# A change to a kernel

A Trainium2 kernel in raw Bass. Each change is traced through the code before it is run; then its result is given, and at the end why.

## The inputs

The reference program's inputs, by name, type and shape:

~~~text
x: float32 [32, 128, 128]
ctx_1024: float32 [32, 128, 128]
L0_attn_ddlerp_w: float32 [128, 128]
L0_attn_mix_r: float32 [128]
L0_attn_mix_k: float32 [128]
L0_attn_mix_v: float32 [128]
L0_attn_mix_g: float32 [128]
L0_attn_mix_w: float32 [128]
L0_attn_r_w: float32 [128, 128]
L0_attn_k_w: float32 [128, 128]
L0_attn_v_w: float32 [128, 128]
L0_attn_g_w: float32 [128, 128]
L0_attn_w_w: float32 [128, 128]
L0_attn_out_w: float32 [128, 128]
L0_attn_gn_weight: float32 [128]
L0_attn_gn_bias: float32 [128]
L0_xattn_wq_w: float32 [128, 1024]
L0_xattn_wq_b: float32 [1024]
L0_xattn_wk_w: float32 [128, 1024]
L0_xattn_wk_b: float32 [1024]
L0_xattn_wv_w: float32 [128, 1024]
L0_xattn_wv_b: float32 [1024]
L0_xattn_mk: float32 [1, 128, 1024]
L0_xattn_mv: float32 [1, 128, 1024]
L0_xattn_wo_w: float32 [1024, 128]
L0_xattn_wo_b: float32 [128]
L0_ffn_router_w: float32 [8, 128]
L0_ffn_w1: float32 [8, 512, 128]
L0_ffn_b1: float32 [8, 512]
L0_ffn_w2: float32 [8, 128, 512]
L0_ffn_b2: float32 [8, 128]
L1_attn_mask: int32 [2, 256]
L1_attn_Wq: float32 [128, 128]
L1_attn_Wk: float32 [128, 128]
L1_attn_Wv: float32 [128, 128]
L1_attn_gq: float32 [8]
L1_attn_bq: float32 [8]
L1_attn_gk: float32 [8]
L1_attn_bk: float32 [8]
L1_attn_Wo: float32 [128, 128]
L1_attn_bo: float32 [128]
L1_xattn_W_proj: float32 [128, 128]
L1_xattn_b_proj: float32 [128]
L1_ffn_weight: float32 [128, 128]
L1_ffn_bias: float32 [128]
L1_ffn_delta_w: float32 [128, 4]
L1_ffn_delta_act: float32 [1]
~~~

## The kernel

This version passes the check below. Parts that the changes do not touch are left out, as marked.

~~~python
from contextlib import ExitStack
import concourse.bass as bass
from concourse import mybir
F32 = mybir.dt.float32
F32R = mybir.dt.float32r
BF16 = mybir.dt.bfloat16
U32 = mybir.dt.uint32
I32 = mybir.dt.int32
ALU = mybir.AluOpType
ACT = mybir.ActivationFunctionType
AX = mybir.AxisListType
D = 128
T = 128
SEQS = 32
GS = 4
GROUPS = SEQS // GS
N = GS * T
H = 16
DH = D // H
DK = 64
MEM = 128
KEYS = T + MEM
E = 8
F = 512
# ... lines 25 to 44 left out
SLOTS = 16
UNITS = SLOTS * GROUPS
LAG_PT, LAG_PV, LAG_OT = 2, 3, 4
BANK7 = {"norm": -45, "dd": -44, "v": -36, "r": -35, "k": -33, "w": -32, "g": -24, "o": -15, "og": -11, "out": -9,
         "xt": -7, "cxt": 26, "lg": 27, "cum": 30}
FIRST, LAST = -53, UNITS + 25
HOMES = 6
BLOCKS = [("self", 0), ("self", 1)]
for _g in range(GROUPS - 2):
    BLOCKS += [("local", _g), ("self", _g + 2)]
BLOCKS += [("local", GROUPS - 2), ("local", GROUPS - 1)]
SELF_AT = [8 * BLOCKS.index(("self", _g)) for _g in range(GROUPS)]
LOCAL_AT = [8 * BLOCKS.index(("local", _g)) for _g in range(GROUPS)]
UNITS_H = 8 * len(BLOCKS)
SELF = {"load": -44, **{f"gather{k}": 2 * k - 48 for k in range(2 * GS)},
# ... lines 60 to 82 stand in the diff
FIRST_GATHER = 37
SECOND_GATHER = (44, 52, 60, 68)
FRONT = {**{f"sum{b}": at for b, at in enumerate((40, 41, 43, 45))}, "stat0": 44, "stat1": 46, "pow": 48, "nm": 48, "xn0": 48,
         "xn1": 49, "bias": 53,
         "square": 54, "reduce": 56, "guess": 57, "inv0": 57, "inv1": 58, "inv2": 59, "norm0": 60, "norm1": 61}
SECOND_SUMS = {0: 49, 1: 57, 2: 65, 3: TILES + 1}
SECOND_STATS = {58: [0, 1], 66: [2], TILES + 1: [3]}
# ... lines 90 to 96 stand in the diff
LOCAL_EDGE = {**LOCAL, **{f"{name}{b}": at + 2 * b for b in range(GS)
                          for name, at in (("e_stat", -6), ("e_nm", -5), ("v", -2))},
              "e0": -4, "e1": -2, "e2": 0, "e3": 2, "ft_eps0": 15, "ft_nm0": 16}
BANK7_H = ("dxt", "qk0", "qk1", "v", "kt", "qt", "e0", "e1", "e2", "e3", "ft", "fmm")
MIDDLE = (("qk0", 1), ("qt", 1), ("kt", 3))
FIRST_H, LAST_H = -2, UNITS_H + 21
def group_at(slot, offset):
    g, r = divmod(slot - offset, SLOTS)
    return g if r == 0 and 0 <= g < GROUPS else None
def self_at(slot, name):
    for g, start in enumerate(SELF_AT):
        offset = SELF[name]
        if g and slot == SELF_BY_SLOT.get(g, {}).get(name, None if offset is None else start + offset):
            return g
    return None
def local_at(slot, name):
    for g, start in enumerate(LOCAL_AT):
        if slot == start + (LOCAL_EDGE if g in (0, GROUPS - 2, GROUPS - 1) else LOCAL)[name]:
            return g
    return None
# ... lines 117 to 126 left out
def chain_at(slot, name):
    for c, (g, lo, hi) in enumerate(CHAINS):
# ... lines 129 to 147 left out
SEMS = (
# ... lines 149 to 161 left out
    "h7", "h7_read", "in_ctk0", "in_ctk1",
    "in_kt0", "in_kt1", "st_o0", "st_o1",
    "d_cmb", "d_mv", "d_ve", "d_rs", "d_nm", "d_xn", "d_xb", "d_sq", "d_v", "d_gs", "d_inv", "d_qkn", "in_sd0", "in_sd1", "in_se",
# ... lines 165 to 167 left out
    "h_s", "h_max", "h_t", "h_q2", "in_q", "h_st", "h_exp", "h_sel", "h_pv", "h_ot", "h_back", "h_on", "h_tr", "h_oth",
    "h_wo", "h_add",
)
def decoder(nc, d):
    ctx = ExitStack()
    with ctx:
        S = {n: ctx.enter_context(nc.semaphore(n)) for n in SEMS}
# ... lines 175 to 228 left out
        def quantise_parts(eng, dst, src, n, factor, scratch, small):
            nb = n * NB
            v = [t[:, 0:n, :].rearrange("p b (k c) -> p (b k) c", c=BLK) for t in scratch]
            s = src.rearrange("p b (k c) -> p (b k) c", c=BLK)
            o = dst.rearrange("p b (k c) -> p (b k) c", c=BLK)
# ... lines 234 to 254 left out
        def ln_heads(dve, k, seqs, src, mv_sem):
            before = st_steps[0]
            for b in seqs:
                nc.vector.bn_stats(st[:, k, b, :], src[:, b, :]).then_inc(S["ln_st"], 1)
            st_steps[0] += len(seqs)
            for n, b in enumerate(seqs):
# ... lines 261 to 268 left out
        def ln_tails(dve, k, seqs, src, dst, rs_sem, rs_count, done):
            dve.wait_ge(S[rs_sem], rs_count)
            for b in seqs:
                nc.vector.tensor_scalar(dst[:, b, :], src[:, b, :], mvs[:, k, b, 0:1], rstd[:, k, b:b + 1],
# ... lines 273 to 277 left out
        def ln_scale(act, k, b, src, dst, done):
            nc.scalar.activation(dst, src, ACT.Identity, bias=nmr[:, k, b:b + 1], scale=rstd[:, k, b:b + 1])\
# ... lines 280 to 306 left out
        def load(eng, loads, sem):
            with nc.allow_non_contiguous_dma(reason="weights, once"):
                for dst, src in loads:
                    eng.dma_start(dst[tuple(slice(None) for _ in dst.shape)], src).then_inc(S[sem], 16)
        kv_qk = ctx.enter_context(nc.sbuf_tensor("kv_qk", [128, E * F], F32, side="right"))
# ... lines 312 to 314 left out
        r8_w1, qt = [sb_shared(n, E * F) for n in ("r8_w1", "qt")]
        kt_w2 = sb_shared("kt_w2", 8 * (N + MEM))
        mixing = sb_shared("mixing", 11 * N + GS * (T + 1))
        xnC = sb_shared("xnC", N).rearrange("p (b n) -> p b n", b=GS)
        one, num, tile_mine, tile_at = [mixing[:, at:at + n] for at, n in ((1536, ROUNDS * E), (1536 + ROUNDS * E, ROUNDS),
                                                                           (1856, 128), (1984, 1))]
        def gates(dve, g, half_tanh):
            here = slice(GS * g, GS * g + GS)
# ... lines 323 to 330 left out
        def first_phase():
# ... lines 332 to 352 left out
            QT = qt.rearrange("p (c n) -> p c n", n=N)
            KT = kt_w2.rearrange("p (c n) -> p c n", n=N + MEM)
            mkT = KT[:, :, N:N + MEM]
            V = sb1("V", [128, GS, H * DK])
            KV = kv_qk.rearrange("p (j n) -> p j n", n=N)
            R8 = r8_w1.rearrange("p (j n) -> p j n", n=N)
# ... lines 359 to 361 left out
            lerp = mixing[:, 0:3 * N].rearrange("p (k n) -> p k n", n=N)
            th, dif, now_less, r_out, v_out, kk, dec, gs = [mixing[:, k * N:(k + 1) * N] for k in range(3, 11)]
            XS = mixing[:, 11 * N:].rearrange("p (b t) -> p b t", b=GS)
            tT = sb1("tT", [128, N])
# ... lines 366 to 369 left out
            xTb = sb1("xTb", [128, N])
            ctP = sb1("ctP", [128, 2, N])
# ... lines 372 to 386 left out
            def filled(name, g):
                return b7[name, g] + 1
# ... lines 389 to 408 left out
            def rows(g):
                return slice(GS * g, GS * g + GS)
            def unit(i):
                g, u = divmod(i, SLOTS)
# ... lines 413 to 415 left out
            def qk_chunk(s):
                g, k = divmod(s + 8, SLOTS)
                return (g, 2 * (k // 4) + k % 2, k % 4 < 2) if 0 <= g < GROUPS else None
            def v_chunk(s):
                for half, offset in ((0, -5), (1, 3)):
                    for b in range(GS):
                        g = group_at(s, offset + 2 * b)
                        if g is not None:
                            return g, b, half
                return None
            def projected(s):
                for half in range(2):
                    for b in range(GS):
                        g = group_at(s, 8 + 8 * half + 2 * b)
                        if g is not None and (g < GROUPS - 1 or half == 0):
                            return g, b, half
# ... lines 432 to 441 left out
            def sync_program(sp):
                sp.dma_start(x1[:, :, :], d["x"][rows(0)].rearrange("b t c -> t b c")).then_inc(S["in_x1"], 16)
                load(sp, loads_0, "ld_w")
                load(sp, loads_a, "ld_a")
                for s in range(FIRST, LAST):
# ... lines 447 to 452 left out
                    if g is not None:
                        sp.wait_ge(S["b7_read"], filled("v", g))
# ... lines 455 to 458 left out
                    if g is not None:
                        sp.wait_ge(S["b7_read"], filled("r", g))
# ... lines 461 to 474 left out
                    if g is not None:
                        if g:
                            sp.wait_ge(S["b7"], filled("o", g - 1))
# ... lines 478 to 491 left out
                    if g is not None:
# ... lines 493 to 497 left out
                        if g == 0:
                            load(sp, loads_b, "ld_b")
# ... lines 500 to 509 left out
                    if s == UNITS - 24:
# ... lines 511 to 513 left out
                        sp.dma_start(mixing[:, 8 * N:8 * N + E * D], bcast(d["b2"].rearrange("e h -> (e h)"), 0, 128))\
# ... lines 515 to 520 left out
                    for half, after in ((0, UNITS - 8), (1, UNITS)):
                        if s == after:
                            sp.wait_ge(S["b_s"], after)
                            e0, e1 = half * E // 2, (half + 1) * E // 2
# ... lines 525 to 528 left out
            def pool_program(pool):
                nc.gpsimd.memset(zero[:, :], 0.0)
                for s in range(FIRST, LAST + 16):
                    for j in range(DH if s > 0 else 0):
# ... lines 533 to 539 left out
                        if g is not None:
                            pool.wait_ge(S["b_nd"], s)
                            pool.wait_ge(S["b7_read"], filled("k", g))
# ... lines 543 to 567 left out
                    for k in range(2 * GS):
# ... lines 569 to 573 left out
                        if g is not None:
                            halved = g == GROUPS - 1
                            h, b = (k // 2 % 2, k // 4 * 2 + k % 2) if halved else divmod(k, GS)
# ... lines 577 to 584 left out
            def tensor_program(pe):
# ... lines 586 to 599 left out
                def reached(sem, n):
                    if n:
                        pe.wait_ge(S[sem], n)
                def transposed(src):
                    for b in range(GS):
                        m = nc.tensor.transpose(bank7[:, b * T:(b + 1) * T], src[:, b * T:(b + 1) * T], ident[:, :])
# ... lines 606 to 609 left out
                for s in range(FIRST, LAST):
# ... lines 611 to 616 left out
                    if 0 <= s < UNITS:
# ... lines 618 to 622 left out
                        for cc in range(2):
                            for hh in range(2):
                                part, c = slice(64 * hh, 64 * hh + 64), 2 * hq + cc
                                keys = KT[part, c, :].rearrange("p (m k) -> p m k", k=T)[:, b:GS + 1:GS - b, :]
                                m = nc.tensor.matmul(scores(s)[:, hh, cc * KEYS:(cc + 1) * KEYS], QT[part, c, b * T:(b + 1) * T],
                                                     keys, start=True, stop=True)
                        m.then_inc(S["b_s"], 1)
                    i = s - LAG_PT
                    if 0 <= i < UNITS:
# ... lines 632 to 638 left out
                        for kb in range(2):
                            for h in range(4):
                                k = 4 * kb + h
                                for half in range(2):
                                    part = slice(64 * half, 64 * half + 64)
                                    m = nc.tensor.transpose(P[:, 4 + half, 64 * k:64 * k + 64],
# ... lines 645 to 658 left out
                    for k, (name, home) in enumerate((("r", 0), ("v", 1), ("k", 2), ("w", 0))):
# ... lines 660 to 732 left out
                    if chunk:
                        g, c, keys = chunk
                        reached("b_q", n_q)
                        reached("b_k", n_k)
                        if keys:
# ... lines 738 to 741 left out
                        else:
                            pe.wait_ge(S["b7_read"], filled("xt", g))
# ... lines 744 to 747 left out
                    if chunk:
                        g, b, half = chunk
# ... lines 750 to 754 left out
                        nc.tensor.matmul(P[:, 4, :], ctP[:, g % 2, b * T:(b + 1) * T],
                                         wv[:, half * 512:(half + 1) * 512], start=True, stop=True)\
# ... lines 757 to 759 left out
                    if chunk:
                        g, b, half = chunk
# ... lines 762 to 764 left out
                        pe.wait_ge(S["b_ot"], SLOTS * g + 8 * half + 4 + b + 1)
                        for c in range(4):
                            m = nc.tensor.matmul(P[:, 4, 0:128], aoT[:, b, 4 * half + c, :], wo[:, 4 * half + c, :],
# ... lines 768 to 771 left out
                    if 0 <= i < UNITS:
# ... lines 773 to 777 left out
                        for cc in range(2):
                            for kb in range(2):
                                for hh in range(2):
                                    head = 4 * hq + 2 * cc + hh
                                    src = (V[:, b, :] if kb == 0 else mv[:, :])[:, head * DK:(head + 1) * DK]
                                    h = 2 * hh + cc
                                    m = nc.tensor.matmul(P[64 * hh:64 * hh + 64, 6, cc * T:(cc + 1) * T], src,
# ... lines 785 to 789 left out
            def scalar_program(act):
                act.wait_ge(S["su_set"], 2)
                nc.scalar.activation(rs[:, 0, 0:GS], mhalf[:, :], ACT.Tanh)
                def got(name, g):
                    act.wait_ge(S["b7"], filled(name, g))
# ... lines 795 to 802 left out
                for s in range(FIRST, LAST):
# ... lines 804 to 815 left out
                    if 0 <= i < UNITS:
                        if i >= 2:
                            act.wait_ge(S["b_pv"], i - 1)
                        for half in range(2):
                            act.wait_ge(S["b_pt"], 2 * i + half + 1)
                            nc.scalar.copy(ptS[:, i % 2, :].rearrange("p (k q) -> p k q", q=T)[:, :, 64 * half:64 * half + 64],
                                           P[:, 4 + half, :].rearrange("p (k q) -> p k q", q=64)).then_inc(S["b_pts"], 1)
# ... lines 823 to 851 left out
                    if g is not None:
# ... lines 853 to 856 left out
                        act.wait_ge(S["b7_read"], filled("dd", g))
                        nc.scalar.activation(th[:, :], th[:, :], ACT.Tanh, scale=0.5).then_inc(S["a_th"], 1)
                    for name, dst, sem, count in (("r", r_out, "st_r", 16), ("v", v_out, "st_v", 16),
                                                  ("k", kk, "a_kv", DH)):
                        g = group_at(s, BANK7[name])
                        if g is not None:
                            got(name, g)
                            if g:
                                act.wait_ge(S[sem], count * g)
                            nc.scalar.copy(dst[:, :], bank7).then_inc(S["b7_read"], 1)
# ... lines 867 to 880 left out
                    for name, dst in (("o", on), ("xt", xTb[:, :])):
                        g = group_at(s, BANK7[name])
                        if g is not None:
                            got(name, g)
                            nc.scalar.copy(dst, bank7).then_inc(S["b7_read"], 1)
# ... lines 886 to 901 left out
                    if chunk:
                        g, c, keys = chunk
                        if keys:
                            act.wait_ge(S["b_kp"], 8 * g + c + 1)
                            nc.scalar.activation(KT[:, c, 0:N], P[:, 3, :], ACT.Identity, bias=bqk[:, 1, c:c + 1])\
# ... lines 907 to 911 left out
            def setup(dve):
# ... lines 913 to 924 left out
                for k in range(2):
                    spread = wqk[:, k * 128:(k + 1) * 128].rearrange("p (j c a) -> p a j c", j=4, c=DH)
                    nc.vector.tensor_tensor(spread, wD[:, k * 128:(k + 1) * 128].rearrange("p (a j c) -> p a j c", j=4, c=DH),
# ... lines 928 to 941 left out
            def vector_program(dve):
# ... lines 943 to 952 left out
                def last_adds(s, seqs):
                    g = GROUPS - 1
                    for b in seqs:
# ... lines 956 to 969 left out
                for s in range(FIRST, LAST):
                    chunk = v_chunk(s - 1)
                    if chunk:
                        g, b, half = chunk
                        part = slice(half * 512, (half + 1) * 512)
# ... lines 975 to 980 left out
                    if chunk:
                        g, b, half = chunk
# ... lines 983 to 1002 left out
                    if chain:
                        c, g, lo, hi = chain
                        dve.wait_ge(S["b7"], filled("cum", c))
# ... lines 1006 to 1010 left out
                        dve.wait_ge(S["b7_read"], filled("cum", c))
# ... lines 1012 to 1030 left out
                    if g is not None:
                        if g >= 3:
                            dve.wait_ge(S["b7"], filled("xt", g - 3))
                        ln_tails(dve, 0, ALL, x1, xn, "a_rs", g + 1, "a_xn")
                    g = group_at(s, -43)
                    if g is not None:
                        dve.wait_ge(S["b7_read"], filled("norm", g))
# ... lines 1038 to 1051 left out
                    for i, (offset, home) in enumerate(((-39, 0), (-38, 1), (-34, 2), (-33, 0), (-32, 1))):
                        g = group_at(s, offset)
                        if g is not None:
                            dve.wait_ge(S["a_dif"], 3 * g + 3)
                            if i < 3 and g:
                                dve.wait_ge(S["b7"], filled("g", g - 1))
                            elif i >= 3:
                                dve.wait_ge(S["b7"], filled("rv"[i - 3], g))
# ... lines 1060 to 1065 left out
                    if g is not None:
                        dve.wait_ge(S["b7_read"], filled("w", g))
# ... lines 1068 to 1072 left out
                    if g is not None:
                        dve.wait_ge(S["b7_read"], filled("g", g))
# ... lines 1075 to 1077 left out
                    if g is not None:
                        dve.wait_ge(S["b7_read"], filled("o", g))
# ... lines 1080 to 1092 left out
                    if g is not None:
                        dve.wait_ge(S["b7_read"], filled("og", g))
# ... lines 1095 to 1098 left out
                    if g is not None:
                        home = xb[:, g % 3, :, :]
                        dve.wait_ge(S["in_xb"], 16 * g + 16)
                        dve.wait_ge(S["b7"], filled("out", g))
                        nc.vector.tensor_tensor(home, home, b3(bank7), ALU.add).then_inc(S["b7_read"], 1)
                        dve.wait_ge(S["b7_read"], filled("out", g))
# ... lines 1105 to 1107 left out
                    if g is not None:
                        if g + 2 < GROUPS:
                            dve.wait_ge(S["b7"], filled("norm", g + 2))
                        else:
                            dve.wait_ge(S["b7"], filled("xt", g - 1))
# ... lines 1113 to 1131 left out
                    if chain:
                        c, g, lo, hi = chain
                        dve.wait_ge(S["b7_read"], filled("lg", c))
# ... lines 1135 to 1153 left out
                    if chain:
                        c, g, lo, hi = chain
                        here = slice(GS * g + lo, GS * g + hi)
# ... lines 1157 to 1186 left out
                    for j in range(DH):
                        g = group_at(s, -31 + 2 * j)
                        if g is not None and s <= 0:
                            dve.wait_ge(S["b7_read"], filled("k", g))
# ... lines 1191 to 1207 left out
                    if chain:
                        c, g, lo, hi = chain
                        dve.wait_ge(S["b7"], filled("lg", c))
                        nc.vector.tensor_copy(lg[:, lo:hi, :], bank7[:, lo * E:hi * E].rearrange("p (b e) -> p b e", e=E))\
                          .then_inc(S["b7_read"], 1)
                nc.vector.tensor_tensor(mask4[:, :], mask8[:, 0:4], mask8[:, 4:8], ALU.add)
            own.close()
            return sync_program, pool_program, tensor_program, scalar_program, vector_program
        def homes_of_groups():
            def sb_home(name, shape):
                return ctx.enter_context(nc.sbuf_tensor(name, shape, F32))
            return (sb_home("packed", [128, 2, N]), sb_home("qT1", [128, 4, N]), sb_home("kT1", [128, 4, N]), sb_home("vD", [128, 2, GS, H, 32]),
                    sb_home("xh3", [128, HOMES, GS, 128]), sb_home("ya", [128, GS, 128]), sb_home("yb", [128, GS, 128]),
                    sb_home("xnD", [128, GS, 128]), sb_home("xTd", [128, N]), sb_home("qkv", [128, 2, GS, 256]),
                    sb_home("qkq", [128, GS, 256]), sb_home("hn3", [128, 3, 128]))
# ... lines 1223 to 1231 stand in the diff
                return own.enter_context(nc.sbuf_tensor(name, shape, dt))
            w1, w2, b1, b2 = r8_w1, kt_w2[:, 0:E * F], mixing[:, 0:E * D], mixing[:, 8 * N:8 * N + E * D]
            packed, qT1, kT1, vD, xb, ya, yb, xnD, xTd, qkv, qkq, hn3 = homes
            qT0, kT0 = [kv_qk[:, k * 4 * N:(k + 1) * 4 * N].rearrange("p (a n) -> p a n", a=4) for k in range(2)]
            xt = sb2("xt", [128, LOADS, 128])
            xT = sb2("xT", [128, 3, 128])
            w1t = sb2("w1t", [128, 3, F])
            hT = sb2("hT", [128, 3, FC, 128])
            yt = sb2("yt", [128, STORES, 128])
            valid = sb2("valid", [128, ROUNDS, E])
            upto = sb2("upto", [128, ROUNDS * E])
            cand = sb2("cand", [128, 8])
            candi = sb2("candi", [128, 2], I32)
            vals = sb2("vals", [128, 3])
            place_of = [sb2(f"place{k}", [128, 2, SEQS]) for k in range(5)]
# ... lines 1247 to 1255 left out
            front_use = {what: n for n, what in enumerate(FRONT_TURNED[t] for t in sorted(FRONT_TURNED))}
# ... lines 1257 to 1262 left out
            def sync_program(sp):
                sp.wait_ge(S["m_tab"], 1)
                for v in first_and_last(0, BY_SP, mybir.EngineType.SP):
                    sp.dma_start(xs[bass.ds(v, T), :], zero[:, :]).then_inc(S["m_zd"], 16)
                sp.wait_ge(S["m_tab"], 2)
                ins = dict(enumerate(table(mybir.EngineType.SP, 2, 0, ROWS - T)))
                sp.wait_ge(S["m_zd"], 16 * (E + 1))
                sp.wait_ge(S["c_sc"], 16 * 2 * GS * GROUPS)
                for t in range(TILES + LOADS + 2):
                    if t < TILES:
                        if t and t % BATCH == 0:
                            ins.update(enumerate(table(mybir.EngineType.SP, 2, t, ROWS - T), t))
                        if t >= LOADS:
                            sp.wait_ge(S["m_xt"], t - LOADS + 1)
                        sp.dma_start(xt[:, t % LOADS, :], xs[bass.ds(ins.pop(t), T), :])\
                          .then_inc(S[f"in_m{t % LOADS}"], 16)
                    for k, (name, dst) in enumerate((("kt", kT0), ("qt", qT0))):
# ... lines 1280 to 1286 stand in the diff
                          .then_inc(S["m_xb"], 16)
                    k = t - LOADS - 2
                    if k >= 0:
                        sp.wait_ge(S["m_y"], k + 1)
                        sp.dma_start(ys[k * T:(k + 1) * T, :], yt[:, k % STORES, :])\
                          .then_inc(S[f"st_m{k % STORES}"], 16)
            def pool_program(pool):
                def gather(g, k):
                    b, h = divmod(k, 2)
                    rounds = GS if g == 0 else GS * g + b + 1
                    if k == 0 or (g and h == 0):
                        for n in range(STORES):
                            pool.wait_ge(S[f"st_m{n}"], 16 * rounds * E // STORES)
                    if g:
                        pool.wait_ge(S["d_cmb"], 2 * (GS * g - GS + b) + 2)
# ... lines 1302 to 1307 left out
                for t in range(TILES):
                    if t % BATCH == 0:
                        es.update(enumerate(table(mybir.EngineType.Pool, 0, t, (E - 1) * F), t))
# ... lines 1311 to 1313 left out
                    for n, (home_of, value) in enumerate(((vD[:, 0], 0.0), (vD[:, 1], 0.0), (kT0, 1.0), (kT1[:, :, :], 1.0))):
# ... lines 1315 to 1325 left out
                    for b, at in enumerate(SECOND_GATHER):
# ... lines 1327 to 1336 left out
            def tensor_program(pe):
# ... lines 1338 to 1351 left out
                def front(name, b):
# ... lines 1353 to 1367 left out
                    else:
                        pe.wait_ge(S["d_qkn"], 2)
                        at = 128 if name == "kt" else 0
# ... lines 1371 to 1385 left out
                for t in range(TILES + 2):
# ... lines 1387 to 1389 left out
                    if t < TILES:
                        if t % BATCH == 0:
                            es.update(enumerate(table(mybir.EngineType.PE, 0, t, (E - 1) * F), t))
# ... lines 1393 to 1401 left out
            def scalar_program(act):
# ... lines 1403 to 1406 left out
                def front(name, b):
# ... lines 1408 to 1417 left out
                    elif name == "kt":
                        act.wait_ge(S["in_g"], 16 * 16)
                        m = nc.scalar.activation(packed[:, 0, :], bank, ACT.Identity, bias=gbs[:, 3:4], scale=gbs[:, 2:3])
                    else:
                        m = nc.scalar.activation(packed[:, 1, :], bank, ACT.Identity, bias=gbs[:, 1:2], scale=gbs[:, 0:1])
# ... lines 1423 to 1447 left out
            def vector_program(dve):
# ... lines 1449 to 1506 left out
                def sums(g, b):
# ... lines 1508 to 1510 left out
                    for k, (rows_of, gate) in enumerate(((ya, gate_a), (yb, gate_b))):
# ... lines 1512 to 1573 left out
        def third_phase(homes):
# ... lines 1575 to 1577 left out
            packed, qT1, kT1, vD, xb, ya, yb, xnD, xTd, qkv, qkq, hn = homes
            xnE = sb3("xnE", [128, GS, 128])
            packedE = sb3("packedE", [128, N])
            vE = sb3("vE", [128, GS, H, 32])
            kTe = sb3("kTe", [128, 2, 4, N])
            qTd, kTd = [(kv_qk[:, k * 4 * N:(k + 1) * 4 * N].rearrange("p (a n) -> p a n", a=4), other)
                        for k, other in enumerate((qT1, kT1))]
            qTe = sb3("qTe", [128, 4, N])
# ... lines 1586 to 1593 left out
            xfT = sb3("xfT", [128, N])
# ... lines 1595 to 1599 left out
            for s in range(FIRST_H, LAST_H):
                for middle in (True, False):
                    for name in BANK7_H:
                        g = (self_at if name in SELF else local_at)(s, name)
# ... lines 1604 to 1612 left out
            turned = P[:, 6, :]
            def filled(name, g):
                return h7[name, g] + 1
            def rows(g):
                return slice(GS * g, GS * g + GS)
            def home(g):
                return xb[:, g % HOMES, :, :]
            def home_loads(g):
                return 16 * (len(range(g % HOMES, TILES, LOADS)) + 1)
            def key_loads(g):
                return 16 * (4 * GS * (g // 2 + 1) + g % 2)
            def unit(u):
                kind, g = BLOCKS[u // 8]
                return kind == "local", g, (u % 8) // 2, u % 2
            def pass_of(u):
# ... lines 1628 to 1635 stand in the diff
                return 4 * (2 * t + j // 2) + 2 * r + j % 2
            def copied(eng):
                eng.wait_ge(S["in_g"], 16 * 17)
            def sync_program(sp):
                sp.wait_ge(S["m_y"], TILES)
                for k in range(STORES):
                    sp.wait_ge(S[f"st_m{k}"], 16 * len(range(k, TILES, STORES)))
                sp.wait_ge(S["m_pad"], 6)
                sp.dma_start(vE[:, :, :, :], vD[:, 1]).then_inc(S["in_g"], 16)
# ... lines 1645 to 1657 stand in the diff
                            if g:
                                sp.wait_ge(S["h_st"], LOCAL_AT[g - 1] + 2 * b + 2)
# ... lines 1660 to 1666 stand in the diff
                        sp.dma_start(home(g), xres[rows(g)].rearrange("b t c -> t b c"))\
                          .then_inc(S[f"in_m{g % HOMES}"], 16)
                    g = local_at(s, "load")
                    if g is not None:
                        if g >= 2:
                            sp.wait_ge(S["e_vm"], GS * (g - 1))
# ... lines 1673 to 1682 stand in the diff
                    g = local_at(s, "store")
                    if g is not None:
                        sp.wait_ge(S["h7_read"], filled("fmm", g))
                        sp.dma_start(d["out"][rows(g)].rearrange("b t c -> t b c"), home(g))\
                          .then_inc(S[f"st_o{g % 2}"], 16)
                for k in range(2):
                    sp.wait_ge(S[f"st_o{k}"], 16 * (GROUPS // 2))
            def pool_program(pool):
                for s in range(FIRST_H, LAST_H):
                    for k in range(2 * GS):
                        g = self_at(s, f"gather{k}")
                        if g is not None:
                            b, h = divmod(k, 2)
                            at = GS * g + b
                            pool.wait_ge(S["d_cmb"], 2 * (at - GS) + 2)
                            if 0 <= s - 3 < UNITS_H:
                                pool.wait_ge(S["h_st"], s - 2)
                            else:
                                pool.wait_ge(S["h_s"], s + 1)
                            pool.indirect_dma_start((ya, yb)[h][:, b, :], None, ys,
                                                    bass.IndirectOffsetOnAxis(slot_out[:, h, at:at + 1], 0))\
                                .then_inc(S[f"in_ya{b}"], 16)
                    u = s - 3
                    if 0 <= u < UNITS_H:
# ... lines 1707 to 1724 left out
                    for b in range(GS):
                        g = local_at(s, f"e_stat{b}")
                        if g is not None:
                            ln_scalars(pool, 1, b, b + 1, "e_mv", GS * g + b + 1, "e_nm")
                        g = local_at(s, f"v{b}")
# ... lines 1730 to 1741 left out
                    for k in range(2):
                        g = local_at(s, f"ft_eps{k}")
                        if g is not None:
                            ln_scalars(pool, 2, 2 * k, 2 * k + 2, "f_mv", GS * g + 2 * k + 2, "f_nm")
                    g = local_at(s, "ft_bias")
# ... lines 1747 to 1750 left out
            def tensor_program(pe):
                def bank7_free(name, g):
                    if h7[name, g]:
                        pe.wait_ge(S["h7_read"], h7[name, g])
                def turn(bank, src):
                    for b in range(4):
                        m = nc.tensor.transpose(bank[:, b * T:(b + 1) * T], src[:, b, :], ident[:, :])
                    return m
                def operands(s, middle):
# ... lines 1760 to 1764 left out
                    for name, at in (("kt", 128), ("qt", 0)):
# ... lines 1766 to 1770 left out
                    for b in range(GS):
                        g = local_at(s, f"e{b}")
# ... lines 1773 to 1776 left out
                def products(s, middle):
                    for k in range(2):
                        g = self_at(s, f"qk{k}")
                        if g and ((f"qk{k}", g) in MIDDLE) == middle:
                            bank7_free(f"qk{k}", g)
                            pe.wait_ge(S["h7_read"], filled("dxt", g))
# ... lines 1783 to 1787 left out
                def maxima(n):
                    if 0 <= n < UNITS_H // 2:
# ... lines 1790 to 1793 left out
                for s in range(FIRST_H, LAST_H):
                    def score(u, a, k):
                        local, g, b, r = unit(u)
                        q, keys = queries(local, g), kTe[:, g % 2] if local else kTd[g % 2]
                        cols, part = slice(b * T, (b + 1) * T), slice(64 * r + 32 * k, 64 * r + 32 * k + DH)
                        return nc.tensor.matmul(scores[:, k, a, :], q[part, a, cols], keys[part, a, cols], start=False,
                                                stop=(a == 3))
                    def score_turned(u, a, k):
                        local, g, b, r = unit(u)
                        keys = kTe[:, g % 2] if local else kTd[g % 2]
                        cols, part = slice(b * T, (b + 1) * T), slice(64 * r + 32 * k, 64 * r + 32 * k + DH + 1)
                        return nc.tensor.matmul(scoresT[:, k, a, :], keys[part, a, cols], queries(local, g)[part, a, cols],
                                                start=True, stop=True)
                    u = s - 3
                    if 0 <= s < UNITS_H:
                        local, g, b, r = unit(s)
                        if s:
                            pe.wait_ge(S["h_max"], s)
                        else:
                            pe.wait_ge(S["m_fr_read"], len(FRONT_TURNED))
                        for k in range(2):
                            nc.tensor.matmul(P[:, k, :], identb[:, :], bcast(maskb[:, local, :], 1, 4),
                                             start=True, stop=False)
                        if local:
# ... lines 1818 to 1824 stand in the diff
                            pe.wait_ge(S["h_exp"], u)
                    for a in range(4):
                        if 0 <= s < UNITS_H:
                            score(s, a, 0)
                            m = score(s, a, 1)
                            if a == 3:
                                m.then_inc(S["h_s"], 1)
                        if 0 <= u < UNITS_H:
                            score_turned(u, a, 0)
                            m = score_turned(u, a, 1)
                            if a == 3:
                                m.then_inc(S["h_st"], 1)
                    products(s, True)
                    operands(s, True)
                    u = s - 5
                    if 0 <= u < UNITS_H:
# ... lines 1841 to 1844 left out
                        pe.wait_ge(S["h_q2"], min(s, UNITS_H) // 2)
                        if s >= 9:
                            pe.wait_ge(S["h_oth"], min(s - 7, UNITS_H) // 2)
                        if local:
                            pe.wait_ge(S["e_vm"], GS * g + b + 1)
                        elif g:
                            pe.wait_ge(S["h7_read"], filled("v", g))
# ... lines 1852 to 1859 left out
                    if 0 <= u < UNITS_H:
# ... lines 1861 to 1868 left out
                    if 0 <= u < UNITS_H and u % 2:
                        n = pass_of(u)
                        pe.wait_ge(S["h_on"], n + 1)
                        pe.wait_ge(S["h_ot"], min(s - 5, UNITS_H))
# ... lines 1873 to 1876 left out
                    if 0 <= u < UNITS_H and u % 2:
# ... lines 1878 to 1885 left out
                    if g:
                        bank7_free("v", g)
                        pe.wait_ge(S["h7_read"], filled("dxt", g))
# ... lines 1889 to 1893 left out
                    g = local_at(s, "ft")
# ... lines 1895 to 1898 left out
                    g = local_at(s, "fmm")
                    if g is not None:
                        bank7_free("fmm", g)
                        pe.wait_ge(S["h7_read"], filled("ft", g))
                        for b in range(GS):
                            m = nc.tensor.matmul(bank7[:, b * T:(b + 1) * T], xfT[:, b * T:(b + 1) * T], wqT[:, :],
                                                 start=True, stop=True)
                        m.then_inc(S["h7"], 1)
                    if s % 2:
                        maxima(s // 2)
            def scalar_program(act):
                def got(name, g):
                    act.wait_ge(S["h7"], filled(name, g))
                def turned_rows(s, middle):
                    g = self_at(s, "dxt")
                    if g is not None and (("dxt", g) in MIDDLE) == middle:
                        got("dxt", g)
                        nc.scalar.copy(xTd[:, :], bank7).then_inc(S["h7_read"], 1)
                def operands(s, middle):
                    for k, name in enumerate(("kt", "qt")):
# ... lines 1919 to 1925 stand in the diff
                        g = local_at(s, f"e{b}")
                        if g is not None and ((f"e{b}", g) in MIDDLE) == middle:
                            got(f"e{b}", g)
                            if g:
                                act.wait_ge(S["in_se"], local_spread(g - 1, b))
                            cols = slice(b * T, (b + 1) * T)
                            nc.scalar.activation(packedE[:, cols], bank7[:, cols], ACT.Copy, scale=DH ** -0.5)\
                              .then_inc(S["h7_read"], 1)
                def products(s, middle):
                    for k in range(2):
                        g = self_at(s, f"qk{k}")
                        if g and ((f"qk{k}", g) in MIDDLE) == middle:
                            got(f"qk{k}", g)
                            if k == 0 and g > 2:
                                act.wait_ge(S["h7"], filled("qt", g - 2))
                            elif k == 0 and g == 2:
                                act.wait_ge(S["m_fr"], len(FRONT_TURNED))
                            nc.scalar.copy(qkv[:, g % 2, 2 * k:2 * k + 2, :].rearrange("p b n -> p (b n)"), bank7)\
                              .then_inc(S["h7_read"], 1)
                for s in range(FIRST_H, LAST_H):
                    if s == 0:
# ... lines 1947 to 1949 left out
                        nc.scalar.copy(kTe[:, 0, :, :].rearrange("p a n -> p (a n)"),
                                       mask4[:, 1:2].to_broadcast([128, 4 * N])).then_inc(S["m_pad"], 1)
                    n = s // 2 - 1
                    if s % 2 == 0 and 0 <= n < UNITS_H // 2:
                        local, g, b, r = unit(2 * n)
                        act.wait_ge(S["h_t"], n + 1)
                        if n:
                            act.wait_ge(S["in_q"], 16 * n)
                        nc.scalar.copy(mxT[:, :], mx_bank).then_inc(S["h_q2"], 1)
                        act.wait_ge(S["h_q2"], n + 1)
                        act.dma_start(queries(local, g)[DH:128:32, :, b * T:(b + 1) * T],
                                      mxT[:, :]).then_inc(S["in_q"], 16)
                    turned_rows(s, True)
                    u = s - 3
                    if 0 <= u < UNITS_H:
# ... lines 1965 to 1971 left out
                    if 0 <= u < UNITS_H and u % 2:
# ... lines 1973 to 1978 left out
                    if 0 <= u < UNITS_H:
# ... lines 1980 to 1987 left out
                    if g:
                        got("v", g)
                        if g >= 2:
                            act.wait_ge(S["h_pv"], SELF_AT[g - 2] + 8)
                        else:
                            copied(act)
                        nc.scalar.copy(vD[:, g % 2, :, :, 0:DH], bank7.rearrange("p (b h c) -> p b h c", b=GS, c=DH))\
                          .then_inc(S["h7_read"], 1)
                    operands(s, False)
                    g = local_at(s, "ft")
                    if g is not None:
                        got("ft", g)
                        nc.scalar.copy(xfT[:, :], bank7).then_inc(S["h7_read"], 1)
                    g = self_at(s, "square")
                    if g is not None:
                        act.wait_ge(S["h7_read"], filled("qk1", g))
# ... lines 2004 to 2010 left out
                    for b in range(GS):
                        g = local_at(s, f"e_nm{b}")
                        if g is not None:
                            act.wait_ge(S["e_nm"], GS * g + b + 1)
                            if g:
                                act.wait_ge(S["h7"], filled(f"e{b}", g - 1))
                            ln_scale(act, 1, b, home(g)[:, b, :].rearrange("p (a j c) -> p a j c", a=4, j=4),
                                     xnE[:, b, :].rearrange("p (j c a) -> p a j c", j=4, c=DH), "e_xn")
                    for k in range(2):
                        g = self_at(s, f"xn{k}")
                        if g is not None:
                            act.wait_ge(S["d_nm"], g + 1)
                            if g >= 2:
                                act.wait_ge(S["h7"], filled("dxt", g - 1))
                            for b in (2 * k, 2 * k + 1):
                                ln_scale(act, 0, b, home(g)[:, b, :], xnD[:, b, :], "d_xn")
                    for k in range(2):
                        g = local_at(s, f"ft_nm{k}")
                        if g is not None:
                            act.wait_ge(S["f_nm"], 2 * g + k + 1)
                            if g:
                                act.wait_ge(S["h7"], filled("ft", g - 1))
                            for b in (2 * k, 2 * k + 1):
                                ln_scale(act, 2, b, home(g)[:, b, :], xf[:, b, :], "f_xn")
            def vector_program(dve):
# ... lines 2036 to 2039 left out
                for s in range(FIRST_H, LAST_H):
                    if 0 <= s < UNITS_H:
# ... lines 2042 to 2049 left out
                    if 0 <= u < UNITS_H and u % 2:
# ... lines 2051 to 2075 left out
                    for b in range(GS):
                        g = local_at(s, f"e_stat{b}")
# ... lines 2078 to 2081 left out
                    for b in range(GS):
                        g = local_at(s, f"ft_stat{b}")
# ... lines 2084 to 2087 left out
                    for b in range(GS):
                        g = self_at(s, f"sum{b}")
                        if g is not None:
# ... lines 2091 to 2094 left out
                            for k, (rows_of, gate) in enumerate(((ya, gate_a), (yb, gate_b))):
# ... lines 2096 to 2106 left out
                    for k in range(4):
                        g = local_at(s, f"quant{k}")
# ... lines 2109 to 2114 left out
                    g = local_at(s, "sum")
                    if g is not None:
                        dve.wait_ge(S["f_yb"], g + 1)
                        dve.wait_ge(S["h7"], filled("fmm", g))
                        nc.vector.tensor_tensor(home(g), home(g), b3(bank7), ALU.add).then_inc(S["h7_read"], 1)
                    u = s - 8
                    if 0 <= u < UNITS_H and u % 2:
# ... lines 2122 to 2164 left out
def kernel(**inputs):
# ... lines 2166 to 2203 left out
    for name in ("scr_r", "scr_v"):
        d[name] = nc.dram_tensor(name, (128, N), F32, kind="Internal").ap()
# ... lines 2206 to 2208 left out
~~~

## The check

Each version is built for the chip and then run in the instruction-level simulator with its race detector on. The run must end, and the outputs must be finite and agree with the reference within bounds. A version can fail by a data race, a semaphore race, a deadlock, NaN or inf, wrong values, a read of memory that it has not written, or a refusal by the build. The simulator fills memory that was never written with NaN and refuses most reads of bytes that still belong to an earlier tile.

## Change 1, to the kernel above

~~~diff
--- before.py
+++ after.py
@@ -60,23 +60,23 @@
         "sum0": -40, "sum1": -38, "sum2": -30, "sum3": -29, "stat0": -28, "stat1": -27, "nm": -26, "xn0": -26, "xn1": -26,
         "dxt": -25, "bias": -25, "qk0": -23, "qk1": -22, "square": -21, "v": -19, "reduce": -20,
         "guess": -19, "inv0": -18, "inv1": -16, "norm0": -14, "norm1": -13,
-        "kt": -12, "qt": -11}
+        "kt": -12, "qt": -11, "spread0": -11, "spread1": -9, "spread2": -7, "spread3": -5}
 SELF_BY_SLOT = {
     1: {"load": None, **{f"gather{k}": None for k in range(2 * GS)},
         "sum0": None, "sum1": None, "sum2": None, "sum3": None, "stat0": None, "stat1": -2, "nm": -1, "xn0": -1, "xn1": -1,
         "dxt": 1, "bias": 7, "qk0": 2, "qk1": 2, "square": 2, "v": 7,
         "reduce": 3, "guess": 3, "inv0": 4, "inv1": 4, "norm0": 5, "norm1": 5,
-        "kt": 5, "qt": 6},
+        "kt": 5, "qt": 6, "spread0": 6, "spread1": 7, "spread2": 8, "spread3": 9},
     2: {**{f"gather{k}": k // 2 for k in range(2 * GS)},
         "sum0": 2, "sum1": 2, "sum2": 6, "sum3": 7, "stat0": 8, "stat1": 8, "nm": 9, "xn0": 9, "xn1": 10,
         "dxt": 11, "bias": 11, "qk0": 13, "qk1": 15, "square": 15, "v": 17, "reduce": 16,
         "guess": 17, "inv0": 18, "inv1": 19, "norm0": 20, "norm1": 20,
-        "kt": 21, "qt": 22},
+        "kt": 21, "qt": 22, "spread0": 22, "spread1": 23, "spread2": 25, "spread3": 26},
     3: {**{f"gather{k}": 9 + k for k in range(2 * GS)},
         "sum0": 12, "sum1": 14, "sum2": 19, "sum3": 20, "stat0": 14, "stat1": 20, "nm": 21, "xn0": 21, "xn1": 22,
         "dxt": 23, "bias": 23, "qk0": 24, "qk1": 25, "square": 27, "v": 27, "reduce": 28, "guess": 29,
         "inv0": 30, "inv1": 31, "norm0": 32, "norm1": 33,
-        "kt": 34, "qt": 35},
+        "kt": 34, "qt": 35, "spread0": 35, "spread1": 37, "spread2": 39, "spread3": 41},
     4: {**{f"gather{k}": 17 + k for k in range(2 * GS)}, "sum0": 23, "sum1": 24, "stat0": 29},
     5: {"sum0": 35, "sum1": 40},
 }
@@ -90,7 +90,7 @@
 FRONT_TURNED = {51: ("dx", 0), 52: ("qk", 0), 53: ("qk", 1), 54: ("v", 0),
                 62: ("kt", 0), 63: ("qt", 0)}
 FRONT_SPREAD = 69
-LOCAL = {"load": -10, "e_stat0": -8, "e_stat1": -4, "e_stat2": -2, "e_stat3": 0, "e_nm0": -7, "e_nm1": -3, "e_nm2": -1,
+LOCAL = {"load": -10, **{f"keys{b}": 2 * b - 9 for b in range(GS)}, "e_stat0": -8, "e_stat1": -4, "e_stat2": -2, "e_stat3": 0, "e_nm0": -7, "e_nm1": -3, "e_nm2": -1,
          "e_nm3": 1, "e0": -6, "e1": -2, "e2": 0, "e3": 4, "v0": -3, "v1": -1, "v2": 1, "v3": 3,
          **{f"ft_stat{b}": 10 + 2 * b for b in range(GS)}, "ft_eps0": 12, "ft_nm0": 13, "ft_eps1": 16, "ft_nm1": 17,
          "quant0": 18, "quant1": 20, "quant2": 21, "quant3": 23, "ft_bias": 19, "ft": 24, "fmm": 25, "sum": 25, "store": 26}
@@ -1223,9 +1223,11 @@
         def normed(qkv, g, k, y3):
             x = qkv[:, g % 2, 2 * k:2 * k + 2, :].rearrange("p b (j c a) -> p (b j) c a", c=DH, a=4)
             nc.vector.tensor_tensor(x, x, bcast(y3[:, 16 * k:16 * k + 16, :], 2, DH), ALU.mult).then_inc(S["d_qkn"], 1)
-        def spread_heads(sp, dst, src, cols, sem):
-            for j in range(4):
-                sp.dma_start(dst[32 * j:32 * j + DH, :, cols], src[32 * j:32 * j + 32, cols]).then_inc(S[sem], 16)
+        def spread_heads(sp, dst, src, seqs, sem):
+            for b in seqs:
+                cols = slice(b * T, (b + 1) * T)
+                for j in range(4):
+                    sp.dma_start(dst[32 * j:32 * j + DH, :, cols], src[32 * j:32 * j + 32, cols]).then_inc(S[sem], 16)
         def second_phase(homes):
             own = ExitStack()
             def sb2(name, shape, dt=F32):
@@ -1280,7 +1282,7 @@
                         if t == FRONT_SPREAD + k:
                             sp.wait_ge(S["m_fr_read"], front_use[name, 0] + 1)
                             sp.wait_ge(S["m_pad"], PADS)
-                            spread_heads(sp, dst, packed[:, k, :], slice(0, N), "in_sd0")
+                            spread_heads(sp, dst, packed[:, k, :], range(GS), "in_sd0")
                     g, other_tile = divmod(t - BATCH - 2, 4)
                     if 0 <= g < HOMES and not other_tile:
                         sp.dma_start(xb[:, g, :, :], xres[GS * g:GS * g + GS].rearrange("b t c -> t b c"))\
@@ -1628,8 +1630,10 @@
                 return u // 2
             def queries(local, g):
                 return qTe if local else qTd[g % 2]
-            def self_spread(g):
-                return 16 * 8 * (g // 2 + 1)
+            def self_spread(g, b):
+                return 16 * 8 * (GS * (g // 2) + (b // 2 + 1) * 2)
+            def turned_maxima(s):
+                return 16 * min(s // 2, UNITS_H // 2)
             def local_spread(g, b):
                 return 16 * 4 * (GS * g + b + 1)
             def head_at(r, t, j):
@@ -1645,13 +1649,18 @@
                 sp.wait_ge(S["m_pad"], 7)
                 sp.dma_start(kTe[:, 1, :, :], kTe[:, 0, :, :]).then_inc(S["in_kt1"], 16)
                 for s in range(FIRST_H, LAST_H):
-                    for k, (name, dst) in enumerate((("kt", kTd), ("qt", qTd))):
-                        g = self_at(s, name)
-                        if g is not None:
+                    for n in range(4):
+                        g = self_at(s, f"spread{n}")
+                        if g is not None:
+                            half, k = divmod(n, 2)
                             if g >= 2:
                                 sp.wait_ge(S["h_st"], SELF_AT[g - 2] + 8)
-                            sp.wait_ge(S["h7_read"], filled(name, g))
-                            spread_heads(sp, dst[g % 2], packed[:, k, :], slice(0, N), f"in_sd{g % 2}")
+                            sp.wait_ge(S["h7_read"], filled(("kt", "qt")[k], g))
+                            if half:
+                                sp.wait_ge(S[f"in_sd{g % 2}"], self_spread(g, 0))
+                            if s >= SELF_AT[1]:
+                                sp.wait_ge(S["in_q"], turned_maxima(s))
+                            spread_heads(sp, (kTd, qTd)[k][g % 2], packed[:, k, :], (2 * half, 2 * half + 1), f"in_sd{g % 2}")
                     for b in range(GS):
                         g = local_at(s, f"e{b}")
                         if g is not None:
@@ -1660,7 +1669,8 @@
                             sp.wait_ge(S["h7_read"], filled(f"e{b}", g))
                             if g or b:
                                 sp.wait_ge(S["in_se"], local_spread(g, b) - 64)
-                            spread_heads(sp, qTe, packedE, slice(b * T, (b + 1) * T), "in_se")
+                            sp.wait_ge(S["in_q"], turned_maxima(s))
+                            spread_heads(sp, qTe, packedE, (b,), "in_se")
                     g = self_at(s, "load")
                     if g is not None and g >= HOMES:
                         sp.wait_ge(S[f"st_o{g % 2}"], 16 * ((g - HOMES) // 2 + 1))
@@ -1673,10 +1683,16 @@
                             sp.wait_ge(S["h_st"], LOCAL_AT[g - 2] + 8)
                         else:
                             sp.wait_ge(S["in_kt1"], 16)
+                        if s >= 2:
+                            sp.wait_ge(S["in_q"], turned_maxima(s))
                         sp.dma_start(ctk[:, g % 2, :, :], d["ctx"][rows(g)].rearrange("b t c -> t b c"))\
                           .then_inc(S[f"in_ctk{g % 2}"], 16)
-                        for j in range(4):
-                            for b in range(GS):
+                    for b in range(GS):
+                        g = local_at(s, f"keys{b}")
+                        if g is not None:
+                            if s >= 2:
+                                sp.wait_ge(S["in_q"], turned_maxima(s))
+                            for j in range(4):
                                 sp.dma_start(kTe[32 * j:32 * j + DH, g % 2, :, b * T:(b + 1) * T],
                                              d["ctxT"][GS * g + b].rearrange("(a j r) t -> j r a t", a=4, j=4)[j])\
                                   .then_inc(S[f"in_kt{g % 2}"], 16)
@@ -1818,7 +1834,7 @@
                             pe.wait_ge(S["in_se"], local_spread(g, b))
                             pe.wait_ge(S[f"in_kt{g % 2}"], key_loads(g))
                         else:
-                            pe.wait_ge(S[f"in_sd{g % 2}"], self_spread(g))
+                            pe.wait_ge(S[f"in_sd{g % 2}"], self_spread(g, b))
                     if 0 <= u < UNITS_H:
                         pe.wait_ge(S["in_q"], 16 * (pass_of(u) + 1))
                         if u:
@@ -1919,7 +1935,7 @@
                         g = self_at(s, name)
                         if g is not None and ((name, g) in MIDDLE) == middle:
                             got(name, g)
-                            act.wait_ge(S[f"in_sd{(g - 1) % 2}"], self_spread(g - 1))
+                            act.wait_ge(S[f"in_sd{(g - 1) % 2}"], self_spread(g - 1, GS - 1))
                             nc.scalar.activation(packed[:, k, :], bank7, ACT.Identity, bias=gbs[:, 3 - 2 * k:4 - 2 * k],
                                                  scale=gbs[:, 2 - 2 * k:3 - 2 * k]).then_inc(S["h7_read"], 1)
                     for b in range(GS):
~~~

### Trace

**Step 1. Hunks in order.**
- Tables: `spread0..3` slots are added for self groups, separate from `kt`/`qt`.
- `LOCAL` gains `keys{b}` at 2b-9.
- `spread_heads` takes `seqs` and issues 4 DMAs per sequence, 128 columns each.
- Second phase: group 0's call passes `range(GS)` on `in_sd0`, destinations `kT0`, `qT0`, sources `packed[:, 0]`, `packed[:, 1]`.
- `self_spread(g, b)` gets a new count; `turned_maxima(s)` is new, on `in_q`.
- Third-phase SP: four half spreads per group, a wait between halves on `in_sd{g%2}`, waits on `in_q`.
- Local `e` spread: same 4 DMAs, plus a wait on `in_q`.
- Local loads: the `ctxT` DMAs into `kTe` move to the `keys{b}` slots.
- PE: `self_spread(g, b)` before a self unit's scores.
- ScalarE: `self_spread(g - 1, GS - 1)` before rewriting `packed`.

**Step 2. Totals on `in_sd`.** A half spread is 2 sequences × 4 DMAs × 16 = 128. Four of them make 512 per group. `16 * 8 * (GS * (g // 2) + (b // 2 + 1) * 2)` gives 256 for g=0, b=0; 512 for g=0, b=3; 256 and 512 for g=1 on `in_sd1`; 768 and 1024 for g=2 on `in_sd0`. Group 0's front spread issues 2 × 16 DMAs × 16 = 512. Totals agree at every group's end, so no wait is unreachable by arithmetic.

**Step 3. Do the intermediate counts identify the right DMAs, for g ≥ 1?** For n = 0..3, `half, k = divmod(n, 2)`: k-half 0, q-half 0, k-half 1, q-half 1. Before n = 2 and 3 SP executes `sp.wait_ge(S[f"in_sd{g % 2}"], self_spread(g, 0))`. For g=1 that is 256 on `in_sd1`, reached only when both half-0 spreads have landed, as nothing later has been issued. For g=2 it is 768: the previous 512 came from group 0, and 256 are this group's half 0. A PE wait for b = 0 or 1 at 256 (g=1) can thus be met only by half 0. Closed for g ≥ 1 by that wait.

**Step 4. The same question for g=0.** Its spreads are not in the third-phase loop: `self_at` has `if g and ...`, so g=0 never matches. They come from the second phase:
`spread_heads(sp, dst, packed[:, k, :], range(GS), "in_sd0")` at t = 69 (`kt`) and t = 70 (`qt`).
All 16 k DMAs are issued with no wait on `in_sd0` among them, then 16 q DMAs, again without one. Between t=69 and t=70 SP may wait on `m_y`, `m_xt`, `m_fr_read`, `m_pad`; none is raised by these DMAs.

Order of increments: k sequences 0..3 give 16 × 16 = 256, q sequences 0..3 give the next 256. The PE at third-phase slot 0 has unit(0) = self, g=0, b=0, and runs `pe.wait_ge(S[f"in_sd{g % 2}"], self_spread(g, b))` = `in_sd0 >= 256`. Up to 512 may be arriving.

The Trainium skill's page on DMA says that two DMAs in flight on one semaphore let later completions fill an earlier count, and that completion is not FIFO per issuing engine. So 256 can be reached by any mixture. Even in the issue-order case, 256 means that all k copies landed and no q copy need have landed.

**Step 5. Can another wait cover it before `score(0, a, 0)`?** The matmul reads `q[part, a, cols]`, that is `qTd[0]`, the `kv_qk` storage of `qT0`, and `kTd[0]`, the `kT0` storage.
- PE at s=0: `pe.wait_ge(S["m_fr_read"], len(FRONT_TURNED))` follows ScalarE's reads of the front, which precede the spreads, not their completion.
- Third-phase SP: waits on `m_y`, `st_m`, `m_pad`; none is on `in_sd0`, and SP does not gate PE's first unit here.
- ScalarE: `act.wait_ge(S[f"in_sd{(g - 1) % 2}"], self_spread(g - 1, GS - 1))` for g=1 asks 512, but at the `kt` slot 5, after PE's slots 0 to 3 (b = 0 and 1) could have run.

Some lines between are left out. An unchanged left-out wait was written for the old total, in which group 0 gave 2 × 4 × 16 = 128; such a wait at 128 would not cover 512 either. So the printed change leaves the wait of 256 ambiguous. Units 0 to 3 carry it; units 4 to 7 ask 512, which is the full sum.

**Step 6. Which kind of fault?** The wait `in_sd0 >= 256` can be met by different sets of unordered increments: a semaphore race, seen at the wait itself. The read of `qT0` behind it is a data race as its consequence, met at the later matmul. The old value, 128, was the full total, so it had no such ambiguity.

**Step 7. Do the `in_q` waits deadlock?** `turned_maxima(s)` = 16·(s//2). ScalarE at even slot s issues DMA n = s//2 - 1, so s//2 DMAs by slot s. For g=1, `spread2` at slot 8 waits 64: DMAs n=0..3, the last at ScalarE slot 8, needing `h_t` 4 from PE's `maxima(3)` at slot 7. PE by slot 7 needs only group 0's spreads. Half-1 data are first needed by unit 12, and `spread3` is at slot 9. For g=2, `spread0` at 22 waits 176, fed by PE slot 21, while unit 24 is the first user. For g=3, `spread3` at 41 waits 320 and unit 44 is its first user. At the end, `min(s // 2, UNITS_H // 2)` caps the count. No cycle is visible. The `in_q` increments are serialised by ScalarE's `wait_ge(S["in_q"], 16 * n)`, so these counts are unambiguous.

**Step 8. Is `packed` rewritten early?** ScalarE's `kt` for g=2 at slot 21 waits `in_sd1 >= 512`, all of group 1. g=3 at 34 waits 1024 on `in_sd0`. Each covers both halves.

**Step 9. Moved key loads.** `load` for local g=0 is at slot 6; `keys0..3` at 7, 9, 11, 13; unit 16 is the first user. For g ≥ 2 the slot-free wait `h_st` at `LOCAL_AT[g - 2] + 8` stands in `load`, earlier in the same SP program, so it precedes the keys. For g < 2, `load` for g=1 waits on `in_kt1` at 16 first. `key_loads(g)` still asks the full total of 16 DMAs per group, so it holds.

**Step 10. `e` spreads.** `(b,)` gives 4 DMAs, 64, equal to `local_spread`'s step, and the earlier one is awaited with `- 64`. Correct.

**Step 11. Weighing.** Counts, slots and key moves hold for groups 1 and up. Group 0's 32 concurrent spreads on `in_sd0` meet PE's new wait for half of them, and no printed line orders them. This does not depend on schedule: the ambiguity is in the wait. The forecast is a semaphore race at PE's first self unit, ahead of the data race on `qT0` that would follow.

Verdict before the run: it fails with a semaphore race (chance of passing: 8 in 100).

### Result

The version failed with a semaphore race.

~~~text
SemaphoreRace: PE (I-14208) waits for semaphore $219 in_sd0 >= 256, which can be met by SP (I-1029) (incremented it to 16), SP (I-1030) (incremented it to 32), SP (I-1031) (incremented it to 48), SP (I-1032) (incremented it to 64), SP (I-1033) (incremented it to 80), SP (I-1034) (incremented it to 96), SP (I-1035) (incremented it to 112), SP (I-1036) (incremented it to 128), SP (I-1037) (incremented it to 144), SP (I-1038) (incremented it to 160), SP (I-1039) (incremented it to 176), SP (I-1040) (incremented it to 192), SP (I-1041) (incremented it to 208), SP (I-1042) (incremented it to 224), SP (I-1043) (incremented it to 240), SP (I-1044) (incremented it to 256) and also by SP (I-1055) (incremented it to 272), SP (I-1056) (incremented it to 288), SP (I-1057) (incremented it to 304), SP (I-1058) (incremented it to 320), SP (I-1059) (incremented it to 336), SP (I-1060) (incremented it to
~~~

## Trying a fix

Step 4 found this fault. In the message, I-1029 to I-1044 carry `in_sd0` to 256 (`kt`); the listed I-1055 onwards, cut at I-1060, are `qt`. The PE's 256 therefore names no sequence half. Group 0 must ask for all 512; its spreads have no half boundary.

~~~diff
--- before.py
+++ after.py
@@ -1632,5 +1632,5 @@
                 return qTe if local else qTd[g % 2]
             def self_spread(g, b):
-                return 16 * 8 * (GS * (g // 2) + (b // 2 + 1) * 2)
+                return 16 * 8 * (GS * (g // 2) + (b // 2 + 1 if g else 2) * 2)
             def turned_maxima(s):
                 return 16 * min(s // 2, UNITS_H // 2)
~~~

For group 0 every sequence now asks 128 * 4 = 512, the sum of all 32 front DMAs, so no subset can meet the wait; they are issued in the second phase, so it is reachable. For later groups the counts stay, and SP's wait between halves separates them. The remaining risk is a second fault behind this first one: the `in_q` waits or the moved key loads, which traced without a cycle, or a left-out line. Chance of passing: 85 in 100.

The patched version passed the check.

The pass confirms that 512 removes the semaphore race and that the check finds no second fault behind it; the patched version was not run on a chip. The patch cures the fault and gives up the half-wise start for group 0 alone. "Group 0 must ask for all 512" is too strong: the two front calls could also issue sequences 0 and 1 of both operands first, with a wait before the rest.

## Why change 1 failed

The rule is on the Trainium skill's DMA page: with DMAs in flight on one semaphore, later completions can fill an earlier count, so only a full sum, or a count behind which later DMAs are held, tells what has landed. Before the change the wait asked group 0's full total of 128. A chip could read stale `kT0` or `qT0` through the missing order; timing may hide it.

The trace in hindsight. Steps 3 and 4 decided it: step 3 found the wait that makes a partial count safe from group 1 on, and step 4 found that group 0's copies have none.

Step 5 met left-out lines; its remark that a wait of 128 would not help either holds, and the message settles that none covered the PE's wait.

The data race on `qT0` named in step 6 is not in the message, which names the wait alone; waiting for 512 removes it as well. The failing run does not test steps 7 to 10. The patched version passed with the `in_q` waits and the key loads of those steps unchanged.

To carry over. When a full-count wait on DMA copies is split into partial counts, check every place that issues on that semaphore, including an earlier phase's first group: each partial count needs the later copies held back until it is reached, or its copies need a semaphore of their own, or the wait must ask the full sum.
